# A change to a kernel

A Trainium2 kernel in raw Bass. Each change is traced through the code before it is run; then its result is given, and at the end why.

## The inputs

The reference program's inputs, by name, type and shape:

~~~text
L0_attn_x: float32 [16, 256, 128]
L0_attn_Wq: float32 [128, 1024]
L0_attn_Wkv: float32 [128, 2048]
L0_attn_Wo: float32 [1024, 128]
L0_attn_bo: float32 [128]
L0_ffn_router_W: float32 [128, 15]
L0_ffn_router_b: float32 [15]
L0_ffn_sW1: float32 [128, 128]
L0_ffn_sb1: float32 [128]
L0_ffn_sW2: float32 [128, 128]
L0_ffn_sb2: float32 [128]
L0_ffn_eW1: float32 [15, 128, 128]
L0_ffn_eb1: float32 [15, 128]
L0_ffn_eW2: float32 [15, 128, 128]
L0_ffn_eb2: float32 [15, 128]
L0_c: float32 [16, 128]
L0_wmod: float32 [128, 768]
L1_attn_w_qs: float32 [128, 1024]
L1_attn_w_ks: float32 [128, 1024]
L1_attn_w_vs: float32 [128, 1024]
L1_attn_w_rel_pos_k: float32 [192, 1024]
L1_attn_rel_embed_bias: float32 [1, 8, 1, 128]
L1_attn_rel_pos_bias: float32 [1, 8, 1, 128]
L1_attn_w_out: float32 [1024, 128]
L1_attn_b_out: float32 [128]
L1_ffn_w12: float32 [8, 512, 128]
L1_ffn_w3: float32 [8, 128, 256]
L1_ffn_gate_w: float32 [8, 128]
L1_c: float32 [16, 128]
L1_wmod: float32 [128, 768]
L2_attn_Wqkv: float32 [128, 384]
L2_attn_Wproj: float32 [128, 128]
L2_ffn_gate_w1: float32 [128, 128]
L2_ffn_gate_b1: float32 [128]
L2_ffn_gate_w2: float32 [8, 128]
L2_ffn_gate_b2: float32 [8]
L2_ffn_W1: float32 [512, 128]
L2_ffn_b1: float32 [512]
L2_ffn_W2: float32 [128, 512]
L2_ffn_b2: float32 [128]
L2_ffn_TW1: float32 [8, 512, 128]
L2_ffn_Tb1: float32 [8, 512]
L2_ffn_TW2: float32 [8, 128, 512]
L2_ffn_Tb2: float32 [8, 128]
L2_c: float32 [16, 128]
L2_wmod: float32 [128, 768]
L3_attn_W_q: float32 [128, 128]
L3_attn_W_k: float32 [128, 128]
L3_attn_W_v: float32 [128, 128]
L3_attn_W_o: float32 [128, 128]
L3_ffn_router_w: float32 [128, 8]
L3_ffn_w_gate: float32 [8, 128, 64]
L3_ffn_w_up: float32 [8, 128, 64]
L3_ffn_w_down: float32 [8, 64, 128]
L3_ffn_ws_gate: float32 [128, 128]
L3_ffn_ws_up: float32 [128, 128]
L3_ffn_ws_down: float32 [128, 128]
L3_c: float32 [16, 128]
L3_wmod: float32 [128, 768]
~~~

## The kernel

This version passes the check below. Parts that the changes do not touch are left out, as marked.

~~~python
import math
from contextlib import ExitStack
import numpy as np
import concourse.bass as bass
from concourse import mybir
F32 = mybir.dt.float32
BF16 = mybir.dt.bfloat16
F32R = mybir.dt.float32r
ALU = mybir.AluOpType
ACT = mybir.ActivationFunctionType
AX_X = mybir.AxisListType.X
NB = 16
# ... lines 13 to 24 left out
class Step:
    def __init__(self, base, s, per, items=NB, extra=0):
        self.base, self.s, self.per, self.items, self.extra = base, s, per, items, extra
        self.item = base + s // per
        self.count = base * per + s
# ... lines 30 to 35 left out
    def real(self):
        return not isinstance(self.base, int) or 0 <= self.count < (self.items + self.extra) * self.per
    @property
    def of_next(self):
        return isinstance(self.base, int) and self.count >= self.items * self.per
# ... lines 41 to 43 left out
    def new(self, prepared):
        return self.real and not (isinstance(self.base, int) and self.count < prepared * self.per)
    def number(self, n):
        return isinstance(self.base, int) and self.count == n
    @property
    def last(self):
        return isinstance(self.base, int) and self.count >= (self.items - 1) * self.per
    def ring(self, n):
        return self.s % n
def keep_running(pe, k, bank, count):
    for _ in range(count):
        pe.matmul(bank, k.ident_bf[:], k.ident4[:].rearrange("p a b -> p (a b)"), start=True, stop=True)
# ... lines 56 to 63 left out
def wait(eng, sem, step, each=1, extra=0, item=False):
    if not step.real:
        return
    n = (step.item if item else step.count) * each + each - extra
# ... lines 68 to 103 left out
    wait(act, ready, at, item=True)
# ... lines 105 to 107 left out
    wait(pool, rounded, at, item=True)
    r = at.s // at.per % 2
    pool.tensor_tensor(n.hT2[:, 1, r, :], n.hT[:, r, :], n.hT2[:, 0, r, :], ALU.subtract).then_inc(rest_ready, 1)
def var_of_rows(dve, n, s, when, first, end):
    chain, of = s[when + "_chain"], slice(first, end)
# ... lines 113 to 122 left out
    dve.tensor_tensor(n.var[:, of], m2, half_gap, ALU.add).then_inc(s[when + "_var"], 1)
def std_of_rows(act, n, s, when, first, end):
    act.wait_ge(s[when + "_var"], 1)
    act.activation(n.std[:, first:end], n.var[:, first:end], ACT.Sqrt).then_inc(s[when + "_std"], 1)
def rstd_of_rows(dve, n, s, when, first, end):
    dve.wait_ge(s[when + "_std"], 1)
    dve.reciprocal(n.rstd[:, first:end], n.std[:, first:end]).then_inc(s[when + "_rstd"], 1)
    dve.wait_ge(s[when + "_rstd"], 1)
def late_residual_by_pool(pool, k, s, phase):
    n, gate = k.norms, k.gate[(phase - 1) % 2]
    def weigh_and_add(item, y, count):
        g = gate[:, item, :].unsqueeze(1).to_broadcast([P, NT, P])
        pool.tensor_tensor(n.delta[:], y, g, ALU.mult).then_inc(s["late_weighted"], 1)
        pool.wait_ge(s["late_weighted"], count)
        pool.tensor_tensor(n.x[:, item], n.x[:, item], n.delta[:], ALU.add).then_inc(s["late_added"], 1)
        pool.wait_ge(s["late_added"], count)
# ... lines 139 to 178 left out
def add_residual(dve, n, at, y, gate, bias, chain, per_item, parts, chain0=0):
# ... lines 180 to 196 left out
def residual_by_pool(pool, n, at, y, gate, y_ready, each, weighted, added, item=False):
    wait(pool, added, at.shift(-at.per), item=True)
    wait(pool, y_ready, at, each, item=item)
    g = gate[:, at.item, :].unsqueeze(1).to_broadcast([P, NT, P])
    pool.tensor_tensor(n.delta[:], y, g, ALU.mult).then_inc(weighted, 1)
    wait(pool, weighted, at, item=True)
# ... lines 203 to 209 left out
    wait(pool, taken, at, item=True)
    pool.tensor_tensor(n.delta[:], n.y[:], bias, ALU.add).then_inc(biased, 1)
    wait(pool, biased, at, item=True)
    g = gate[:, at.item, :].unsqueeze(1).to_broadcast([P, NT, P])
    pool.tensor_tensor(n.delta[:], n.delta[:], g, ALU.mult).then_inc(weighted, 1)
    wait(pool, weighted, at, item=True)
    pool.tensor_tensor(n.x[:, at.item, :, :], n.x[:, at.item, :, :], n.delta[:], ALU.add).then_inc(added, 1)
def row_stats(dve, n, at, added):
    wait(dve, added, at, item=True)
# ... lines 219 to 249 left out
    wait(act, ready, at, item=True)
# ... lines 251 to 253 left out
    wait(pool, rounded, at, item=True)
# ... lines 255 to 268 left out
    wait(dve, added, at, 2, item=True)
# ... lines 270 to 428 left out
    at = 0
# ... lines 430 to 442 left out
    at, views = 0, {}
# ... lines 444 to 479 left out
def attention0(nc, d, k, opening):
# ... lines 481 to 485 left out
    with ExitStack() as ctx:
# ... lines 487 to 509 left out
        with nc.Block() as block:
# ... lines 511 to 527 left out
            def _(pool):
                pool.sem_inc(s["ht_cut"], 2)
                def step(at):
# ... lines 531 to 540 left out
                    for j, when in ((0, END - 2), (1, END + 1)):
                        if at.number(when):
# ... lines 543 to 545 left out
            def _(act):
# ... lines 547 to 549 left out
                def step(at):
                    nx, b1, b2, b3 = at.shift(1), at.shift(-1), at.shift(-2), at.shift(-3)
                    def rounded(nx, i):
                        wait(act, s["qk_mm"], nx, 2, 1 - i)
                        act.copy(qk[:, nx.ring(2), i, 0, :], qk_ps[i][:, 0:T]).then_inc(s["qk_rounded"], 1)
                    def exps(h):
                        r = at.ring(2)
                        wait(act, s["nmax"], at, 2, 1 - h)
                        wait(act, s["masked"], at, 2, 1 - h)
                        wait(act, s["pT_mm"], at.shift(-4), 2)
                        act.activation(p[:, at.ring(4), h, 0:P], s_ps[h][:, 0:P], ACT.Exp,
                                       bias=nmax[:, r, h, 0:1], accum_out=sums[:, r, h, 0:1])
                        act.activation(p[:, at.ring(4), h, P:C], s_ps[h][:, T:2 * T], ACT.Exp,
                                       bias=nmax[:, r, h, 1:2], accum_out=sums[:, r, h, 1:2]).then_inc(s["exp"], 1)
                    if b2.real:
                        wait(act, s["pT_mm"], b2, 2, 1)
                        wait(act, s["o_mm"], b2.shift(-2))
                        act.copy(pT[:, b2.ring(2), 0, :], pT_ps[0][:, 0:C]).then_inc(s["pT0"], 1)
                        wait(act, s["pT_mm"], b2, 2)
                        wait(act, s["o_mm"], b2.shift(-2))
                        act.copy(pT[:, b2.ring(2), 1, :], pT_ps[1][:, 0:C]).then_inc(s["pT1"], 1)
                    ni = at.shift(4)
                    for j, when in ((0, END - 3), (1, END)):
                        if at.number(when):
                            ni = Step(0, END + j * PER, PER, NB, 2)
                    if at.p == 4 and ni.new(2) or ni.of_next and ni.real:
                        wait(act, s["ht_mm"], ni, item=True)
                        wait(act, s["pT0"], b2)
                        modulated(act, k, phase, ni, ht_ps, n.hT[:, ni.s // PER % 2, :].rearrange("p (t q) -> p t q", t=NT),
                                  s["ht"])
                    if nx.real:
                        wait(act, s["s_mm"], nx.shift(-2))
                        rounded(nx, 0)
                    if at.real:
                        exps(0)
                    if nx.real:
                        rounded(nx, 1)
                    if at.real:
                        exps(1)
                    if b2.real:
                        wait(act, s["o_mm"], b2)
                        wait(act, s["y_mm"], b2.shift(-2))
                        act.copy(oT[:, b2.ring(2), :], o_ps).then_inc(s["oT"], 1)
                    if nx.real:
                        wait(act, s["v_mm"], nx)
                        wait(act, s["o_mm"], nx.shift(-7 - nx.p % 2))
                        act.copy(v[:, nx.s // 2 % 4, nx.p % 2, :], v_ps).then_inc(s["v"], 1)
                    if at.p == 4 and ni.new(2) or ni.of_next and ni.real:
                        cut_hT(act, n, ni, s["ht"], s["ht_rounded"])
                    if at.number(4):
                        act.activation(opening.size[:], opening.raw_gates[:], ACT.Abs).then_inc(s["gate_size"], 1)
                    if at.number(5):
                        std_of_rows(act, n, s, "late", FIRST, NB)
                    if at.number(END - 7):
                        early_std(act, k, s)
                    if at.p == 2 and b3.real:
                        take_sum(act, n, b3, y_ps, s["y_mm"], s["biased"], s["taken"])
                walk(act, PER, 2, LEAD, LAG, step)
            @block.tensor
            def _(pe):
                pe.sem_inc(s["ht_mm"], 2)
                pe.wait_ge(k.weights_in[phase], 16 * (weight_pieces(phase) - QKV_PIECES))
                def step(at):
                    nx, b1, b2, b3 = at.shift(1), at.shift(-1), at.shift(-2), at.shift(-3)
                    if at.p == 5:
                        wait(pe, s["ht"], at.shift(3), item=True)
                    ni = at.shift(4)
                    for j, when in ((0, END - 3), (1, END)):
                        if at.number(when):
                            ni = Step(0, END + j * PER, PER, NB, 2)
                        if at.number(when + 1):
                            pe.wait_ge(s["ht"], NB + j + 1)
                    if at.p == 4 and ni.new(2) or ni.of_next and ni.real:
                        wait(pe, s["xn"], ni, item=True)
                        wait(pe, s["pT0"], b2.shift(-1))
                        wait(pe, s["pT1"], b2.shift(-1))
                        for t in range(NT):
                            mm = pe.transpose(ht_ps[:, t, :], n.xn[:, t, :], k.ident[:])
                        mm.then_inc(s["ht_mm"], 1)
                    if b2.real:
                        wait(pe, s["p"], b2)
                        wait(pe, s["pT0"], b2.shift(-1))
                        wait(pe, s["pT1"], b2.shift(-1))
# ... lines 633 to 638 stand in the diff
                            for a, c in ((0, 0), (0, 1), (1, 0)):
                                for h in range(2):
                                    mm = pe.matmul(s_ps[h][:, t * T:(t + 1) * T],
                                                   qk[64 * h:64 * h + 64, at.ring(2), 0, a, t * P:(t + 1) * P],
                                                   qk[64 * h:64 * h + 64, at.ring(2), 1, c, :],
                                                   start=(t == 0 and a == 0 and c == 0), stop=(a == 1),
                                                   skip_group_check=True)
                        mm.then_inc(s["s_mm"], 1)
                    if nx.real:
                        item = nx.s // PER % 2
                        if nx.p == 0:
                            wait(pe, s["ht_cut"], nx, item=True)
                        t, first = nx.p % 2, nx.p // 2 * 2 * P
                        wait(pe, s["v"], nx.shift(-1))
                        wait(pe, s["oT"], b3)
                        matmul3(pe, v_ps, halves(item, t * P, (t + 1) * P),
                                [W[:, 2, part, first:first + 2 * P] for part in range(2)]).then_inc(s["v_mm"], 1)
                        for i in range(2):
                            wait(pe, s["qk"], nx.shift(-1), 2, 1 - i)
                            matmul3(pe, qk_ps[i][:, 0:T], [W[:, i, part, nx.p * P:(nx.p + 1) * P] for part in range(2)],
                                    halves(item, 0, T)).then_inc(s["qk_mm"], 1)
                    def mask(h):
                        wait(pe, s["nmax"], at, 2, 1 - h)
                        pe.matmul(s_ps[h][:, 0:P], k.ident_bf[:], k.causal_bf[:], start=False, stop=True,
                                  skip_group_check=True)
                        pe.matmul(s_ps[h][:, T + P:2 * T], k.ident_bf[:], k.causal_bf[:], start=False, stop=True,
                                  skip_group_check=True).then_inc(s["masked"], 1)
                    if at.real:
                        mask(0)
                    if b2.real:
                        wait(pe, s["pT0"], b2)
                        wait(pe, s["pT1"], b2)
                        wait(pe, s["v"], b2.shift(1 - b2.p % 2))
                        wait(pe, s["oT"], b2.shift(-1))
                        r, slot, c = b2.ring(2), b2.s // 2 % 4, b2.p % 2 * P
                        for j in range(NT):
                            for h in range(2):
                                mm = pe.matmul(o_ps[64 * h:64 * h + 64, j * P:T],
                                               v[:, slot, j, c + 64 * h:c + 64 * h + 64],
                                               pT[:, r, h, 0:T] if j == 0 else pT[:, r, h, T:C],
                                               start=(j == 0), stop=(j == 1), skip_group_check=True)
                        mm.then_inc(s["o_mm"], 1)
                    if at.real:
                        mask(1)
                    if b3.real:
                        wait(pe, s["oT"], b3)
                        if b3.p == 0:
                            wait(pe, s["taken"], b3.shift(-PER), item=True)
                        for t in range(NT):
                            mm = pe.matmul(y_ps[:, t * P:(t + 1) * P], oT[:, b3.ring(2), t * P:(t + 1) * P],
                                           w["wo0"][:, b3.p, :], start=(b3.p == 0 and t == 0),
                                           stop=(b3.p == LAST), skip_group_check=True)
                        mm.then_inc(s["y_mm"], 1)
                walk(pe, PER, 2, LEAD, LAG, step)
                keep_running(pe, k, k.banks[0], 5)
            @block.vector
            def _(dve):
                dve.sem_inc(s["xn"], 2)
                def step(at):
                    nx, b1, b2, b3 = at.shift(1), at.shift(-1), at.shift(-2), at.shift(-3)
                    if at.real:
                        for h in range(2):
                            wait(dve, s["s_mm"], at)
                            wait(dve, s["exp"], at.shift(-2), 2)
                            dve.tensor_reduce(nmax[:, at.ring(2), h, :],
                                              s_ps[h][:].rearrange("p (t k) -> p t k", t=NT), AX_X, ALU.max,
                                              negate=True).then_inc(s["nmax"], 1)
                    if b1.real:
                        r = b1.ring(2)
                        wait(dve, s["exp"], b1, 2)
                        dve.tensor_scalar(den[:, r], sums[:, r], EPS, None, ALU.add).then_inc(s["den"], 1)
                        wait(dve, s["den"], b1)
                        dve.reciprocal(rec[:, r], den[:, r]).then_inc(s["rec"], 1)
                        wait(dve, s["rec"], b1)
                        for h in range(2):
                            for t in range(NT):
                                c = p[:, b1.ring(4), h, 0:P] if t == 0 else p[:, b1.ring(4), h, P:C]
                                i = dve.tensor_scalar(c, c, rec[:, r, h, t:t + 1], None, ALU.mult)
                        i.then_inc(s["p"], 1)
                    if nx.real:
# ... lines 719 to 765 left out
        k.psum = ctx.enter_context(nc.psum_tensor("bank", [P, 8 * 512], F32))
        k.banks = [k.psum[:, i * 512:(i + 1) * 512] for i in range(8)]
# ... lines 768 to 817 left out
def softmax_choice(dve, s, spare, at, E, K, r, b, acc_each=None):
# ... lines 819 to 833 left out
        before = at.shift(-at.per)
# ... lines 835 to 855 left out
def ffn0(nc, d, k):
# ... lines 857 to 859 left out
    with ExitStack() as ctx:
# ... lines 861 to 874 left out
        with nc.Block() as block:
# ... lines 876 to 879 left out
            def _(pool):
# ... lines 881 to 883 left out
                def step(at):
                    if at.real and at.p == LAST and not at.last:
                        pair_residual_by_pool(pool, n, at, rows.acc[at.s // PER % 2], k.gate[phase % 2], s["acc"],
                                              at.count * NT2 + NT2, s["weighted"], s["added"])
# ... lines 888 to 939 left out
            def _(pe):
# ... lines 941 to 991 left out
                keep_running(pe, k, k.banks[0], 5)
# ... lines 993 to 1055 left out
def attention1(nc, d, k):
# ... lines 1057 to 1062 left out
    with ExitStack() as ctx:
# ... lines 1064 to 1102 left out
        def prepares(at, whens):
            for j, when in enumerate(whens):
                if at.number(when):
                    return Step(0, END + j * PER, PER, NB, 2)
        def wait_values(eng, sem, at, before=0):
            if at.real:
                eng.wait_ge(sem, at.base * (PER // 4 * NT) + at.s // 4 * NT + at.s % 4 + 1 - before)
        with nc.Block() as block:
# ... lines 1111 to 1212 left out
            def _(pe):
# ... lines 1214 to 1262 left out
                def step(at):
# ... lines 1264 to 1314 left out
                    for when, count in ((END, 7), (END + 1, 3)):
                        if at.number(when):
                            keep_running(pe, k, k.banks[0], count)
# ... lines 1318 to 1330 left out
                keep_running(pe, k, k.banks[0], 4)
# ... lines 1332 to 1410 left out
def ffn1(nc, d, k):
# ... lines 1412 to 1416 left out
    with ExitStack() as ctx:
# ... lines 1418 to 1442 left out
        with nc.Block() as block:
# ... lines 1444 to 1496 left out
            def _(pe):
# ... lines 1498 to 1540 left out
                keep_running(pe, k, k.banks[0], 6)
# ... lines 1542 to 1638 left out
def rope_attention(nc, d, k, phase):
# ... lines 1640 to 1647 left out
    with ExitStack() as ctx:
# ... lines 1649 to 1703 left out
        with nc.Block() as block:
# ... lines 1705 to 1757 left out
            def _(pool):
# ... lines 1759 to 1761 left out
                def clear_future(at):
                    whole = p[:, at.ring(2)]
                    for part, (first, stride) in enumerate(((0, T), (4 * T, P))):
                        blocks = bass.AP(whole.tensor, whole.offset + first, [list(whole.ap[0]), [stride, 4], [1, P]])
                        wait(pool, s["exp"], at, 2, 1 - part)
                        pool.wait_ge(s["spare"], at.count * 2 + part + 1)
# ... lines 1768 to 1832 left out
            def _(pe):
# ... lines 1834 to 1899 left out
                def step(at):
# ... lines 1901 to 1903 left out
                    for when, count in ((-5, 2), (-4, 2), (-1, 2), (0, 9)):
                        if at.number(when):
                            keep_running(pe, k, k.banks[0], count)
# ... lines 1907 to 1969 left out
                keep_running(pe, k, k.banks[0], 5)
# ... lines 1971 to 2050 left out
def ffn2(nc, d, k):
# ... lines 2052 to 2055 left out
    with ExitStack() as ctx:
# ... lines 2057 to 2098 left out
        with nc.Block() as block:
# ... lines 2100 to 2117 left out
            def _(act):
# ... lines 2119 to 2136 left out
                def step(at):
# ... lines 2138 to 2143 left out
                    if at.real and at.count in MERGE_BEHIND and MERGE_BEHIND[at.count] % 2:
                        stage(act.copy, act, MERGE_BEHIND[at.count])
# ... lines 2146 to 2148 left out
                        if at.number(49 + 4 * j):
                            act.wait_ge(s["ht_mm"], NB + j + 1)
                            modulated(act, k, phase, item_step(NB + j), next_ps[j], n.hT[:, j, :], s["ht"])
                through_main(step)
            @block.tensor
            def _(pe):
                pe.sem_inc(s["ht_mm"], 2)
                pe.wait_ge(k.weights_in[phase], 16 * weight_pieces(phase))
                def hidden(i):
                    pe.wait_ge(s["xn"], i + 1)
                    pe.wait_ge(s["ht"], i - 1 if i < HALF + 2 else i)
                    for t in range(NT):
                        mm = pe.transpose(ht_ps(i)[:, t * P:(t + 1) * P], n.xn[:, t, :], k.ident[:])
                    mm.then_inc(s["ht_mm"], 1)
                def gate(i):
                    pe.wait_ge(s["ht"], i + 1)
                    if i > 1:
                        pe.wait_ge(s["sum"], i - 1 if i < HALF else i)
                    if i == HALF:
                        pe.wait_ge(s["g"], 1)
                    pe.matmul(gh_ps(i), w["gw1_2"][:], hT_of(i), start=True, stop=True).then_inc(s["gh_mm"], 1)
                def gates_of(half):
                    pe.wait_ge(s["sum"], HALF * (half + 1))
                    pe.matmul(g_ps, w["gw2"][:], hidden_sum[:, HALF * half:HALF * (half + 1)], start=True, stop=True
                              ).then_inc(s["g_mm"], 1)
                def merge(half, r):
                    j = GROUPS * half + r
                    pe.wait_ge(s["spread"], half + 1)
                    if j >= 2:
                        wait_staged(pe, j - 2)
                    if j > GROUPS + EARLY_MERGES:
                        wait_staged(pe, j - 1)
                    for a in range(0, CAT, 512):
                        b = min(a + 512, CAT)
                        mm = pe.matmul(merge_place(j)[:, a:b], spread[:, half].rearrange("p q b -> p (q b)"),
                                       w["task"][:, r, a:b], start=True, stop=True)
                    mm.then_inc(s["merge_mm"], 1)
                for i in range(HALF):
                    hidden(i + 2)
                    gate(i)
                gates_of(0)
                for r in range(GROUPS):
                    if HALF + 2 + r < NB:
                        hidden(HALF + 2 + r)
                    merge(0, r)
                    gate(HALF + r)
                gates_of(1)
                for r in range(EARLY_MERGES):
                    merge(1, r)
                def step(at):
                    b1 = at.shift(-1)
                    if at.real:
                        if at.p == 0:
                            wait(pe, s["summed"], at, item=True)
                        if at.count == 0:
                            pe.wait_ge(s["g"], 2)
                        wait(pe, s["u"], at.shift(-2))
                        pe.matmul(u_ps[at.ring(2)], merged[:, at.item, at.p * P:(at.p + 1) * P],
                                  hT_of(at.item), start=True, stop=True).then_inc(s["u_mm"], 1)
                    for j in range(2):
                        if at.number(48 + 4 * j):
                            wait_staged(pe, 2 * GROUPS - 1)
                            wait(pe, s["xn"], item_step(NB + j), item=True)
                            for t in range(NT):
                                mm = pe.transpose(next_ps[j][:, t * P:(t + 1) * P], n.xn[:, t, :], k.ident[:])
                            mm.then_inc(s["ht_mm"], 1)
                    if at.number(53):
                        wait(pe, s["ht"], item_step(NB), item=True)
                    if b1.real:
                        wait(pe, s["u"], b1)
                        if b1.count == 0:
                            wait_staged(pe, GROUPS + EARLY_MERGES - 2)
                        if b1.p == 0:
                            wait(pe, s["biased"], b1.shift(-2 * PER), item=True)
                        y = y_ps[b1.item % 2]
                        for t in range(NT):
                            mm = pe.matmul(y[:, t * P:(t + 1) * P], uT[:, b1.ring(2), t * P:(t + 1) * P],
                                           merged[:, b1.item, 512 + b1.p * P:512 + (b1.p + 1) * P],
                                           start=(b1.p == 0 and t == 0), stop=(b1.p == PER - 1),
                                           skip_group_check=True)
# ... lines 2229 to 2234 stand in the diff
            def _(dve):
                dve.sem_inc(s["xn"], 2)
                normalise(dve, n, item_step(2), s["ht_mm"], s["xn"])
                late_residual_by_dve(dve, k, s)
                dve.wait_ge(k.weights_in[phase], 16 * weight_pieces(phase))
                def spread_gates(half):
                    dve.wait_ge(s["g_mm"], half + 1)
                    dve.tensor_scalar(g[:, half], g_ps, 1.0 / T, w["gb2"][:, 0:1], ALU.mult, ALU.add).then_inc(s["g"], 1)
                    dve.wait_ge(s["g"], half + 1)
                    dve.tensor_tensor(spread[:, half], w["own"][:].unsqueeze(2).to_broadcast([P, ROWS, HALF]),
                                      g[:, half].unsqueeze(1).to_broadcast([P, ROWS, HALF]), ALU.mult
                                      ).then_inc(s["spread"], 1)
                def add_base(item):
                    half = item // HALF
                    for x in range(2):
                        dve.wait_ge(placed[x], 16 * (GROUPS // 2) * (half + 1))
                    dve.tensor_tensor(merged[:, item, :], merged[:, item, :], w["base"][:], ALU.add).then_inc(s["summed"], 1)
                for i in range(3, HALF + 3):
                    if i == 5:
                        late_var(dve, k, s, phase)
                    if i == 7:
                        late_rstd(dve, k, s)
                    normalise(dve, n, item_step(i), s["ht_mm"], s["xn"])
                spread_gates(0)
                for r in range(GROUPS):
                    if HALF + 3 + r < NB:
                        normalise(dve, n, item_step(HALF + 3 + r), s["ht_mm"], s["xn"])
                    if r % 2 == 0:
                        stage(dve.tensor_copy, dve, r)
                spread_gates(1)
                stage(dve.tensor_copy, dve, GROUPS)
                for item in range(2):
                    add_base(item)
                ADDS = {0: 2, 2: 3, 4: 4, 6: 5, 8: 6, 10: 7, 22: 8, 24: 9, 25: 10, 26: 11, 28: 12, 29: 13, 30: 14, 32: 15}
                def step(at):
                    if at.real and at.count in ADDS:
                        add_base(ADDS[at.count])
                    if at.real and at.count in MERGE_BEHIND and MERGE_BEHIND[at.count] % 2 == 0:
                        stage(dve.tensor_copy, dve, MERGE_BEHIND[at.count])
                    if at.p == 3 and at.real:
                        wait(dve, s["y_mm"], at)
                        wait(dve, s["weighted"], at.shift(-2 * PER), item=True)
                        y = y_ps[at.item % 2].rearrange("p (t d) -> p t d", t=NT)
                        b2 = merged[:, at.item, CAT - P:CAT].unsqueeze(1).to_broadcast([P, NT, P])
                        dve.tensor_tensor(biased[at.item % 2], y, b2, ALU.add).then_inc(s["biased"], 1)
                    if at.p == 1 and at.shift(-2).real and not at.shift(-2).last:
                        row_stats(dve, n, at.shift(-2), s["added"])
                    if at.number(38):
                        early_var(dve, k, s)
                    if at.number(44):
                        early_rstd(dve, k, s)
                    for j in range(2):
                        if at.number(46 + 4 * j):
                            normalise(dve, n, item_step(NB + j), s["ht_mm"], s["xn"])
                through_main(step)
def ffn3(nc, d, k):
    phase, PER, E, K, PARTS = 7, 5, 8, 6, 3
    n = k.norms
    w = weights(k, phase)
    with ExitStack() as ctx:
        def sb(name, shape, dtype=F32):
            return ctx.enter_context(nc.sbuf_tensor("f3_" + name, shape, dtype))
        hT_rest = sb("hT", [P, 2, T])
        hT = [n.hT[:, 0], n.hT[:, 1], hT_rest[:, 0], hT_rest[:, 1]]
        tanh = sb("tanh", [P, 4, T])
        gated = sb("gated", [P, 2, T])
        hidden = sb("hidden", [P, 2, T])
        scaled = sb("scaled", [P, 2, T])
        share = sb("share", [P, 2, 4, T])
        acc = sb("acc", [P, 2, NT, P])
        rest = sb("rest_of_cw", [P, NT, E])
        zero = sb("zero", [P, NT, E])
        parts = sb("parts", [P, NT, PARTS, E], BF16)
        partsT = sb("partsT", [PARTS * E, T], BF16)
        chosen = sb("chosen", [PARTS * E, 4, P], BF16)
        b = router_tiles(nc, ctx, "f3_", E)
        gu_ps, y_ps = k.banks[0:4], k.banks[4][:, 0:T]
        ht_ps, rt_ps, share_ps = k.banks[5], k.banks[6], k.banks[7]
        partsT_ps = k.banks[5][:].bitcast(BF16)[0:PARTS * E, 0:T]
        names = NORMS + ("xn", "ht_mm", "ht", "rt_mm", "nmax", "rexp", "top", "cw", "parts", "partsT_mm",
# ... lines 2315 to 2321 left out
        with nc.Block() as block:
# ... lines 2323 to 2394 left out
            def _(pe):
                pe.sem_inc(s["ht_mm"], 2)
                pe.wait_ge(k.weights_in[phase], 16 * weight_pieces(phase))
                def step(at):
# ... lines 2399 to 2413 left out
                    if at.p < 2 and at.real:
                        h = at.p
                        if isinstance(at.base, int) and at.count == 0:
# ... lines 2417 to 2593 left out
~~~

## The check

Each version is built for the chip and then run in the instruction-level simulator with its race detector on. The run must end, and the outputs must be finite and agree with the reference within bounds. A version can fail by a data race, a semaphore race, a deadlock, NaN or inf, wrong values, a read of memory that it has not written, or a refusal by the build. The simulator fills memory that was never written with NaN and refuses most reads of bytes that still belong to an earlier tile. The race detector takes semaphore waits and drains, with what follows from them, as order. Queue order serves between TensorE's matmuls and transposes, except in the row-tile case below; on another engine it does not order a compute instruction's write after an earlier compute instruction's read, whatever the distance. It also counts as data races, when nothing orders them, two engines on one PSUM bank and 32-partition quadrant, reads included; two matmuls from different row tiles of one tiling mode into one bank and quadrant; and two Pool instructions in which different Q7 cores both read or both write the same 16 partitions, the cores being counted from each operand's start partition. A wait on an engine's compute instruction covers its earlier compute instructions. Most reads of SBUF or PSUM bytes last written under another tensor's name are refused, padding included.

## Change 1, to the kernel above

~~~diff
--- before.py
+++ after.py
@@ -633,6 +633,9 @@
                         for h in range(2):
                             causal_transposes(pe, pT_ps[h], p[:, b2.ring(4), h, :], k.ident[:]).then_inc(s["pT_mm"], 1)
                     if at.real:
+                        for when, count in ((0, 3), (1, 7)):
+                            if at.number(when):
+                                keep_running(pe, k, k.banks[7], count)
                         wait(pe, s["qk"], at, 2)
                         wait(pe, s["exp"], at.shift(-1), 2)
                         for t in range(NT):
@@ -2229,6 +2232,7 @@
                         mm.then_inc(s["y_mm"], 1)
                     if at.real and at.count in MERGE_BEHIND:
                         merge(1, MERGE_BEHIND[at.count] - GROUPS)
+                keep_running(pe, k, k.banks[2], 10)
                 through_main(step)
                 keep_running(pe, k, k.banks[4], 4)
             @block.vector
~~~

### Trace

1. The diff, hunk by hunk.
   - Hunk 1 (attention0, tensor queue): under `if at.real`, before the waits on `s["qk"]` and `s["exp"]`, 3 matmuls into `k.banks[7]` at count 0 and 7 at count 1. It adds no semaphore.
   - Hunk 2 (ffn2, tensor queue): 10 matmuls into `k.banks[2]` between the last early `merge(1, r)` and `through_main(step)`. It adds no semaphore.

2. Operands. `keep_running` uses `k.ident_bf` as the stationary operand and `k.ident4` flattened as the moving one, with the whole bank as output, `start=True, stop=True`. A bank is `k.psum[:, i*512:(i+1)*512]`, 512 fp32, 2 KiB, so one matmul fills exactly one bank. The Trainium skill's PSUM page caps an output at one bank. `k.ident_bf` is also read by `mask`. Legal.

3. Hunk 1: which bank is number 7? The assignments are left out, so the uses must be sorted. `qk_ps[0..1]`, `s_ps[0..1]` (columns to 2T), `pT_ps[0..1]`, `o_ps`, `v_ps`, `y_ps` and `ht_ps` are ten names for eight banks. The v product waits for `wait(pe, s["oT"], b3)`, as if v and o shared a bank; the ht transposes wait for `pT0`, `pT1`, as if ht lay beside pT. That gives 2+2+2+1+1 = 8.

4. Which roles would be safe at count 0 and count 1?
   - y: first written under `if b3.real`, at count 3, with `start=(b3.p == 0 and t == 0)`. Nobody reads it before. Safe.
   - pT: first written under `if b2.real`, at count 2. Safe. ht beside it: `ni = at.shift(4)` at `at.p == 4` has count 8, which `ni.new(2)` excludes if PER is 8, since 8 < 16; the next one, at count 12, comes later. Safe.
   - s: at count 1 the fillers come before `wait(pe, s["exp"], at.shift(-1), 2)`, so readers of step 0 could be live. Unsafe.
   - qk: the fillers precede `wait(pe, s["qk"], at, 2)`, so the rounding reads could be live. Unsafe.
   - o/v: `act.copy(v..., v_ps)` of the previous step is waited for only later, by `wait(pe, s["v"], nx.shift(-1))`. Unsafe.
   Bank 7 as y or pT closes the question; the printed lines do not contradict this, and they do not prove it.

5. Accumulation in hunk 1. The fillers' start clears the written-bits of bank 7 and sets them again. Is a group open there? With y or pT none is open at counts 0 and 1, and y's first matmul starts with its own clear. Later values are unaffected.

6. Hunk 2: what is still live on the PSUM at that point?
   - ht: `gate(i)` waits `s["ht"], i + 1`, so after gate 15 all 16 hidden tiles are read.
   - gh: `gates_of(1)` waits `s["sum"], HALF * 2`, so all gh reads are over.
   - g: `merge(1, r)` waits `s["spread"], 2`, and spread follows the read of `g_ps`. Over.
   - merge places: `merge` waits only for `wait_staged(pe, j - 2)`, so the last two merges may still be read by `stage`. They hold CAT columns each, two banks a place if CAT is 1024, so about four banks are live.

7. Is bank 2 among those four? `merge_place` is left out. `u_ps` is written at count 0 with no staged wait, so it lies outside the live places. y waits at `b1.count == 0` for `wait_staged(pe, GROUPS + EARLY_MERGES - 2)`, so y overlaps a live place. The first late merge waits for its j-2 only, later ones for j-1 too, which suggests that the late merges share one place. Thus about four banks are free here, those of the finished hidden, gate and u roles. Bank 2 may be one; the printed lines do not say.

8. What follows hunk 2? The u matmuls carry `start=True`; y starts at `b1.p == 0 and t == 0`; merges carry `start=True`. Nothing reads filler data or leans on bits left there. Between TensorE instructions queue order serves, and every filler is a full-array matmul.

9. Deadlock: no wait and no increment is added, so no semaphore value changes. The fillers' delay alone cannot close a cycle.

10. Weighing. The fault to weigh is a bank conflict: bank 7 against qk, s or v readers, or bank 2 against a `stage` copy. The riskiest access is bank 2, with unstaged merges live. The printed waits leave safe roles for both banks, and no printed line puts either in a live role. Forecast: a pass, with a data race as the alternative.

Verdict before the run: it passes the check (chance of passing: 70 in 100).

### Result

The version failed with a data race.

~~~text
PsumBankConflict: PSUM bank conflict (core 0): DVE READ(bank) and the earlier PE WRITE(bank) both use PSUM bank 2, partitions 0-31, and nothing orders them: the earlier instruction is PE instruction #12600 and engine DVE is only synchronized with PE instructions through #12587.
Prior Instruction I-22681 :  PE Matmult out=[dt.float32@bank_set+1024:[[4096, 128], [1, 512]]] in=[dt.bfloat16@ident4_set:[[512, 128], [1, 512]], dt.bfloat16@ident_bf_set:[[128, 128], [1, 128]]] start_tensor_calc=True stop_tensor_calc=True tile_size=(128, 128) tile_position=(0, 0) 
Current Instruction I-23164 : DVE TensorCopy wait:S[f2_placed0]>=64 out=[dt.float32@f2_staged_set:[[2312, 128], [1, 1156]]] in=[dt.float32@bank_set:[[4096, 128], [1, 1156]]]  update:S[f2_staged0]++1
~~~

## Trying a fix

The current line, f2_staged0, is the DVE copy of a merge place: 1156 fp32 from offset 0 fill banks 0 and 1 and 132 columns of bank 2. The prior line is a filler in bank 2 (byte 1024 * 4 = 2048 fp32 words would be bank 4; +1024 counts elements, 2 * 512). DVE knows PE through #12587. Three matmuls of a further merge, likely merge(1, 1), and ten fillers make 13: #12600 is the tenth filler. So the copy is likely stage(dve.tensor_copy, dve, GROUPS), which nothing orders against the added keep_running. A repair that keeps bank 2 and leaves the fillers behind the merges must order that copy before the fillers; wait_staged(pe, GROUPS) does so and keeps the count. Another bank would rest on left-out assignments: even u follows this copy, through summed.

~~~diff
--- before.py
+++ after.py
@@ -2233,4 +2233,5 @@
                     if at.real and at.count in MERGE_BEHIND:
                         merge(1, MERGE_BEHIND[at.count] - GROUPS)
+                wait_staged(pe, GROUPS)
                 keep_running(pe, k, k.banks[2], 10)
                 through_main(step)
~~~

The wait orders the copy out of banks 0 to 2 before the fillers; the other merge place must be disjoint from it. A deadlock is unlikely: DVE runs this copy before add_base(0), whose summed increment the tensor queue awaits at count 0 anyway. Later staged increments need merges behind the wait. The remaining risks are the left-out body of wait_staged and a hidden fault in a later phase; attention0 gave no report. Chance of passing: 90 in 100.

The patched version passed the check.

The run confirms that `wait_staged(pe, GROUPS)` orders the copy before the fillers; the patched version was not run on a chip. It cures the fault and gives up the fillers' overlap with that copy. The bank-7 hunk passed only alongside. "byte 1024 * 4 = 2048 fp32 words" is wrong: 1024 fp32 are 4096 bytes, two banks. The copy's identity, marked likely, and `wait_staged`'s body rest on left-out lines.

## Why change 1 failed

The check requires two engines on one PSUM bank and quadrant to be ordered, reads included. The Trainium skill's PSUM page gives the chip rule behind it: two such accesses at the same time raise `PSUM_COLLISION`. Even without a collision, a filler that lands before the copy replaces 132 unstaged columns. Before the change, count 0 first waited for `s["summed"]`, which `add_base(0)` raises after `stage(dve.tensor_copy, dve, GROUPS)`.

The trace in hindsight. Step 6 found the right hazard, two unstaged merges, but then assumed "two banks a place if CAT is 1024". The printed code forbids that size: the slice that ends at `512 + (b1.p + 1) * P` reaches column 1024 at p = 3, and the bias `merged[:, at.item, CAT - P:CAT]` has to lie beyond it, so CAT is at least 1152 and a place takes three banks.

Step 7 then counted "about four banks" free. Two live places of three banks leave two. Any two disjoint, contiguous three-bank places within eight banks put the lower one's start at bank 2 or below, so it always covers bank 2; the omitted `merge_place` was not needed, granted contiguous places. Its argument from `u_ps` fails too: count 0 has no staged wait of its own, but its wait on `s["summed"]` already stands behind the DVE copy of merge `GROUPS`.

Step 8's "Nothing reads filler data" is false, since the stage copy can. The conclusion of steps 3 to 5, that the fillers in bank 7 are safe, agrees with the last run: the patched version keeps them and passes. Step 10 named the right access and the right alternative, then rated it as a pass. Its ground, that the printed waits "leave safe roles for both banks", is false for bank 2 by the same count.

To carry over. Before placing filler matmuls in a PSUM bank, work out each live tensor's width from its slices, convert it to banks of 512 fp32, and check that every read by another engine of data that the fillers would replace is ordered before the fillers, and every other read or write of those banks by another engine before the fillers or after them.
